# Post-LayerNorm two-layer stack with latent attention, linear recurrence and two FFNs

A Trainium2 kernel in raw Bass, and a series of changes to it. Each change is traced through the code, then its result is given.

The kernel runs a first layer of causal latent attention and a low-rank feed-forward block, then a second layer with a spectrally normalized recurrence and a gated feed-forward block. Attention goes in `NQ` periods of one quad of four heads each, with 11 score tiles per period; queries and keys are split into bf16 parts that travel through the DRAM buffers `q_rows` and `k_rows` into a four-slot ring. TensorE computes two score passes and the value product, VectorE takes row maxima, ScalarE takes exponentials, and gpsimd applies the causal mask. The single PSUM bank `bank_misc` serves the side jobs of the periods in the numbered order that `misc_uses` gives, with `s_mf` counting fills and `s_mr` counting frees. All cross-engine order comes from explicit semaphores, with counts that are either constants or linear in the loop index.

## The inputs

The reference program's inputs, by name, type and shape:

~~~text
L0_attn_x: float32 [8, 512, 128]
L0_attn_W_DKV: float32 [128, 32]
L0_attn_W_UK: float32 [32, 128]
L0_attn_W_UV: float32 [32, 128]
L0_attn_W_UQ: float32 [128, 128]
L0_attn_W_O: float32 [128, 128]
L0_ffn_U1: float32 [128, 32]
L0_ffn_V1: float32 [32, 512]
L0_ffn_b1: float32 [512]
L0_ffn_U2: float32 [512, 32]
L0_ffn_V2: float32 [32, 128]
L0_ffn_b2: float32 [128]
L1_attn_W_A: float32 [128, 128]
L1_attn_W_B: float32 [128, 128]
L1_attn_W_C: float32 [128, 128]
L1_ffn_w_gate: int32 [384, 128]
L1_ffn_w_up: int32 [384, 128]
L1_ffn_w_down: int32 [128, 384]
~~~

## The kernel

This version passes the check below. Parts that the changes do not touch are left out, as marked.

~~~python
from contextlib import ExitStack
import concourse.bass as bass
from concourse import mybir
F32 = mybir.dt.float32
BF16 = mybir.dt.bfloat16
I32 = mybir.dt.int32
ALU = mybir.AluOpType
ACT = mybir.ActivationFunctionType
AX_X = mybir.AxisListType.X
P = 128
SEQ = 512
BLK = SEQ // P
HEADS, HD = 16, 8
HPQ = 4
QUADS = HEADS // HPQ
LAT = 32
RANK = 32
TERMS = 6
ROWS = TERMS * HD
Q_PARTS = (0, 0, 0, 1, 1, 2)
K_PARTS = (0, 1, 2, 0, 1, 0)
RING = 4
MASKED = -1e30
EPS_LN = 1e-5
EPS_NORM = 1e-12
POWER_ITERS = 10
CH = 16
LN_SLOTS = 4
GUESS = float(0x5F3759DF)
DEQUANT = 1.0 / 127.0
def bass_postln_stack(nc, x_in, w_dkv, w_uk, w_uv, w_uq, w_o, u1, v1, b1, u2, v2, b2,
                      w_a, w_b, w_c, w_gate, w_up, w_down, out):
    B = x_in.shape[0]
    FF = v1.shape[1]
    FC = FF // P
    HID = w_gate.shape[0]
    HC = HID // P
    NQ = B * QUADS
    NG = B * SEQ // P // 4
    NB = B * SEQ // CH // P
    SCALE = 1.0 / HD ** 0.5
    TILES = [(j, h, 1, P * (BLK - j)) for j in (0, 1) for h in range(4)]
    TILES += [(2, 0, 2, 2 * P), (2, 2, 2, 2 * P), (3, 0, 4, P)]
    NT = len(TILES)
    P_OFF = [0]
    for j in range(BLK):
        P_OFF.append(P_OFF[-1] + HPQ * P * (BLK - j))
    q_rows = nc.dram_tensor("q_rows", [2, HEADS, ROWS + 2, SEQ], BF16, kind="Internal").ap()
    k_rows = nc.dram_tensor("k_rows", [2, HEADS, ROWS + 2, SEQ], BF16, kind="Internal").ap()
    with ExitStack() as ctx:
        def sb(name, shape, dt=F32):
            return ctx.enter_context(nc.sbuf_tensor(name, shape, dt))
        def sem(name):
            return ctx.enter_context(nc.semaphore(name))
        bank_s1 = ctx.enter_context(nc.psum_tensor("bank_s1", [P, 3, 512], F32))
        bank_s2 = ctx.enter_context(nc.psum_tensor("bank_s2", [P, 3, 512], F32))
        bank_ctx = ctx.enter_context(nc.psum_tensor("bank_ctx", [P, 512], F32))
        bank_misc = ctx.enter_context(nc.psum_tensor("bank_misc", [P, 512], F32))
# ... lines 59 to 149 left out
        s_u0 = sem("start_vector_set")
        s_nch = sem("norm_steps")
        s_scaled = sem("matrices_scaled")
        s_mf = sem("misc_filled")
        s_mr = sem("misc_freed")
        s_hi = sem("high_parts_ready")
        s_mid = [sem("query_mid_parts_ready"), sem("key_mid_parts_ready")]
        s_low = sem("low_parts_ready")
        s_v = sem("values_ready")
        s_qw = sem("query_parts_written")
        s_kw = sem("key_parts_written")
        s_qk = [sem(f"quad_loaded_{i}") for i in range(RING)]
        s_s1 = sem("s1_tiles_done")
# ... lines 163 to 196 left out
        N_HALF = 2 * POWER_ITERS + 1
        SPEC_RES = {1: 0, 2: 1, 3: 2, 5: 3, 6: 4, 7: 5}
        SPEC_PRE, SPEC_PER = 3, 6
        NSTEP = 15
        def spectral_at(n):
            if n == 0:
                return 2
            if n == 25:
                return N_HALF
            if 1 <= n <= 24 and n % 8 in SPEC_RES:
                return SPEC_PRE + SPEC_PER * ((n - 1) // 8) + SPEC_RES[n % 8]
            return None
        LATE_USES = [("U0", 25, 10), ("U1", 26, 0), ("W0", 26, 4), ("W1", 26, 8), ("W2", 27, 8)]
        LATE_USES += [(f"P{k}", 27 + k // 2, (0, 10)[k % 2]) for k in range(8)]
        G_STEPS = {"G0": (0, 1, 27, 4), "G1": (1, 2, 28, 4), "G2": (2, 4, 29, 4), "G3": (4, 8, 30, 4),
                   "G4": (8, 12, 31, 0), "G5": (12, 16, 31, 4)}
        LATE_USES += [(name, g[2], g[3]) for name, g in G_STEPS.items()]
        LATE_USES.append(("X1", 31, 10))
        def misc_uses(n):
            uses = []
            if n >= 1:
                uses.append(("T1", (5, 7, 6, 7)[n % QUADS]))
            if n + 1 < NQ:
                uses.append(("T2", 2))
            if spectral_at(n) is not None:
                uses += [("SA", 0 if n else 4), ("SB", 4 if n else 6)]
            for name, period, slot in LATE_USES:
                if period == n:
                    uses.append((name, slot))
            b, r = divmod(n, QUADS)
            if r == 0 and b >= 1:
                uses.append(("T3", 8))
            if r == 0 and b + 1 < B:
                uses.append(("K", 0))
            if r == 1 and b + 1 < B:
                uses.append(("V", 9))
            if r == 2 and b + 2 < B:
                uses += [("X", 8), ("C", 10)]
            if r == 3 and b + 2 < B:
                uses.append(("Q", 9))
            return sorted(uses, key=lambda u: u[1])
        U_X0, U_Q0, U_C0, U_K0, U_WT, U_SA0, U_SB0, U_X1, U_Q1, U_V0, U_C1, U_SA1, U_T2, U_SB1 = range(1, 15)
        misc_base = [U_SB1]
        for n in range(NQ):
            misc_base.append(misc_base[-1] + len(misc_uses(n)))
        PER_LOOP = misc_base[17] - misc_base[9]
        X1_USE = misc_base[NQ - 1] + [name for name, _ in misc_uses(NQ - 1)].index("X1") + 1
        LOOPS = (NQ - 8) // 8
        class Period:
            def __init__(self, base, it=None):
                self.base, self.it = base, it
                self.uses = [name for name, _ in misc_uses(base)]
# ... lines 249 to 251 left out
            def k(self, per, plus=0):
                static = self.base * per + plus
                return static if self.it is None else self.it * (8 * per) + static
            def b(self, per, plus=0):
                static = self.base // QUADS * per + plus
                return static if self.it is None else self.it * (2 * per) + static
            def half(self):
                h = spectral_at(self.base)
                return h, (lambda per, plus: h * per + plus if self.it is None
                           else self.it * (SPEC_PER * per) + h * per + plus)
            def misc(self, name):
                static = misc_base[self.base] + self.uses.index(name) + 1
                return static if self.it is None else self.it * PER_LOOP + static
            def last_static(self):
                return self.base
        def run_periods(eng, period):
            period(Period(0))
            with eng.Fori(0, LOOPS) as it:
                for base in range(1, 9):
                    period(Period(base, it))
            for base in range(8 * LOOPS + 1, NQ):
                period(Period(base))
# ... lines 274 to 284 left out
        LAST = NG - 1
        EARLY_LN = {(NQ - 2, 5): ("moments", 1, 0), (NQ - 2, 9): ("moments", 1, 1),
# ... lines 287 to 289 left out
        TAIL_LN = [("norm", 1, 2), ("norm", 1, 3)]
# ... lines 291 to 309 left out
        FINAL_LN = [("roots", 4, LAST), ("norm", 4, LAST)]
        LN_STEPS = list(EARLY_LN.values()) + TAIL_LN + [step for steps in DENSE1_LN for step in steps]
        LN_STEPS += [step for parts_ in DENSE2_LN for steps in parts_ for step in steps] + FINAL_LN
        MOMENTS = [step[1:] for step in LN_STEPS if step[0] == "moments"]
        NORMS = [step[1:] for step in LN_STEPS if step[0] == "norm"]
        DVE_ROOTS = [(1, 0), (1, 1), (3, 0), (4, LAST)]
        POOL_ROOTS = [item for item in MOMENTS if item not in DVE_ROOTS]
# ... lines 317 to 320 left out
        CHAIN = {}
# ... lines 322 to 329 left out
        CHAIN_ORDER = [CHAIN[at] for at in sorted(CHAIN)]
        LEVELS = 5
        def chain_count(op):
            return CHAIN_ORDER.index(op) + 1
        TRANSPOSES = []
# ... lines 335 to 371 left out
        def roots_ready(eng, which, j):
            if (which, j) in DVE_ROOTS:
                eng.wait_ge(s_rstd["dve"], DVE_ROOTS.index((which, j)) + 1)
            else:
                eng.wait_ge(s_rstd["pool"], POOL_ROOTS.index((which, j)) + 1)
        block = ctx.enter_context(nc.Block())
        SD = 16 * TERMS
        @block.sync
        def _(sp):
            sp.dma_start(x_nat[:, :, :], x_dram[0]).then_inc(s_x, 16)
            for dst, src in ((wuq_sb[:, :], w_uq), (wdkv_sb[:, :], w_dkv)):
                sp.dma_start(dst, src).then_inc(s_wq, 16)
            sp.wait_ge(s_wpad, 2)
            for j in range(4):
                r = slice(32 * j, 32 * j + 32)
                sp.dma_start(wuk_pad[r, j, :], w_uk).then_inc(s_wkv, 16)
                sp.dma_start(wuv_pad[r, j, :], w_uv).then_inc(s_wkv, 16)
            def write_part(which, seq_par, part):
                rows, of_term, written = ((q_rows, Q_PARTS, s_qw), (k_rows, K_PARTS, s_kw))[which]
                for t in range(TERMS):
                    if of_term[t] == part:
                        sp.dma_start(rows[seq_par, :, t * HD:(t + 1) * HD, :],
                                     parts[:, which, part, :]).then_inc(written, 16)
            def write_rows(which, seq_par, count):
                sp.wait_ge(s_low, count)
                for part in range(3):
                    write_part(which, seq_par, part)
            def load_quad(slot, seq_par, quad, written):
                sp.wait_ge(s_qw, written)
                sp.wait_ge(s_kw, written)
                heads = slice(HPQ * quad, HPQ * quad + HPQ)
                sp.dma_start(q_ring[0:ROWS + 2, slot, :, :],
                             q_rows[seq_par, heads].rearrange("h r n -> r h n")).then_inc(s_qk[slot], 16)
                sp.dma_start(k_ring[0:ROWS + 2, slot, :, :],
                             k_rows[seq_par, heads].rearrange("h r n -> r h n")).then_inc(s_qk[slot], 16)
            def place_max(slot, use):
                sp.wait_ge(s_mr, use)
                for part in range(2):
                    sp.dma_start(q_ring[ROWS + part:ROWS + part + 1, slot, :, :],
                                 max_rows[BLK * HPQ * part:BLK * HPQ * (part + 1), :]).then_inc(s_mdma, 16)
            sp.wait_ge(s_mf, U_X0)
            sp.dma_start(x_nat[:, :, :], x_dram[1]).then_inc(s_x, 16)
            for which in range(2):
                for part, (ready, count) in enumerate(((s_hi, which + 1), (s_mid[which], 1), (s_low, which + 1))):
                    sp.wait_ge(ready, count)
                    write_part(which, 0, part)
            sp.wait_ge(s_ring0, 2)
            sp.wait_ge(s_rowi, 16 * 4)
            load_quad(0, 0, 0, SD)
            load_quad(1, 0, 1, SD)
            load_quad(2, 0, 2, SD)
            place_max(0, U_T2)
            write_rows(0, 1, 3)
            def value(v):
                return v if isinstance(v, int) else sp.to_reg(v)
            def period(n):
                r4, r8 = n.base % QUADS, n.base % 8
                s2_done = value(n.k(NT))
                ahead = (n.base + 3) // QUADS - n.base // QUADS
                written = value(n.b(SD, SD * (1 + ahead)))
                max_use = value(n.misc("T2")) if n.base + 1 < NQ else None
                keys_low, queries_low = value(n.b(2, 4)), value(n.b(2, 3))
                if n.base + 3 < NQ:
                    if n.base >= 1:
                        sp.wait_ge(s_ring0, 2)
                        sp.wait_ge(s_s2, s2_done)
                    load_quad((r4 + 3) % RING, ((r8 + 3) % 8) // 4, (r4 + 3) % QUADS, written)
                if n.base + 1 < NQ:
                    place_max((r4 + 1) % RING, max_use)
                if "K" in n.uses and n.base >= 1:
                    write_rows(0, (r8 // 4 + 1) % 2, queries_low)
                if "K" in n.uses:
                    write_rows(1, (r8 // 4 + 1) % 2, keys_low)
                if r4 == 1 and n.base // QUADS + 2 < B:
                    src = x_dram[n.base // QUADS + 2] if n.it is None else \
                        x_dram[bass.ds(n.b(1, 2), 1)].rearrange("a p k d -> (a p) k d")
                    sp.dma_start(x_nat[:, :, :], src).then_inc(s_x, 16)
            run_periods(sp, period)
            for j, (l4, g) in enumerate(groups):
                sp.wait_ge(s_ln, norm_count(4, j))
                sp.dma_start(out_dram[g][:, 4 * l4:4 * l4 + 4, :],
                             xtok[:, g, 4 * l4:4 * l4 + 4, :]).then_inc(s_out, 16)
            sp.wait_ge(s_out, 16 * NG)
        rest_dmas = 0
        @block.gpsimd
        def _(pool):
            nc.gpsimd.memset(ones[:, :], 1.0).then_inc(s_pset, 1)
            pool.wait_ge(s_pset, 1)
            nc.gpsimd.affine_select(out=ident[:, :], in_=ones[:, :], compare_op=ALU.is_equal, fill=0.0,
                                    base=0, pattern=[[1, P]], channel_multiplier=-1).then_inc(s_ident, 1)
            nc.gpsimd.memset(wuk_pad[:, :, :], 0.0).then_inc(s_wpad, 1)
            nc.gpsimd.memset(wuv_pad[:, :, :], 0.0).then_inc(s_wpad, 1)
            nc.gpsimd.memset(causal[:, :], 0.0).then_inc(s_pset, 1)
            pool.wait_ge(s_pset, 2)
            nc.gpsimd.affine_select(out=causal[:, :], in_=causal[:, :], compare_op=ALU.is_ge, fill=MASKED,
                                    base=0, pattern=[[-1, P]], channel_multiplier=1).then_inc(s_ident, 1)
            pool.wait_ge(s_ident, 1)
            nc.gpsimd.tensor_copy(ident_bf[:, :], ident[:, :]).then_inc(s_ident, 1)
            for n, w in enumerate((w_a, w_b, w_c)):
                pool.dma_start(w_nat[:, n, :], w).then_inc(s_wabc, 16)
            pool.wait_ge(s_fill, 2)
            for seq_par in range(2):
                for i, rows in enumerate((q_rows, k_rows)):
                    pool.dma_start(rows[seq_par, :, ROWS:ROWS + 2, :], filler[:, i, :, :]).then_inc(s_rowi, 16)
            nc.gpsimd.memset(k_ring[:, :, :, :].rearrange("p s h n -> p (s h n)").bitcast(F32), 0.0).then_inc(s_ring0, 1)
            def value(v):
                return v if isinstance(v, int) else pool.to_reg(v)
            def load(dst, src):
                nonlocal rest_dmas
                pool.dma_start(dst, src).then_inc(s_w, 16)
                rest_dmas += 1
            def load_rest():
                load(b2_all[:, :, :], b2.rearrange("(a c d) -> a c d", a=1, c=1).to_broadcast([P, 4, P]))
                pool.wait_ge(s_wpad, 3)
                for j in range(4):
                    load(v2_pad[32 * j:32 * j + 32, j, :], v2)
                load(v1_sb[:, :], v1)
                load(wo_sb[:, :], w_o)
                load(u1_sb[:, :], u1)
                load(u2_sb[:, :, :], u2.rearrange("(c p) r -> p c r", p=P))
                with nc.allow_non_contiguous_dma(reason="512 biases, once"):
                    load(b1_sb[:, :], b1.rearrange("(c p) -> p c", p=P))
                load(wi[:, 0:HC, :], w_gate.rearrange("(c p) d -> p c d", p=P))
                load(wi[:, HC:2 * HC, :], w_up.rearrange("(c p) d -> p c d", p=P))
                load(wi[:, 2 * HC:3 * HC, :], w_down.rearrange("d (c h) -> d c h", h=P))
                for g in range(NB):
                    pool.dma_start(xtok[:, g, :, :], x_tok_dram[g]).then_inc(s_xtok, 16)
            def low_part(which, count):
                pool.wait_ge(s_mid[which], count)
                nc.gpsimd.tensor_tensor(parts[:, which, 2, :], rest[:, which, :], parts[:, which, 1, :],
                                        ALU.subtract).then_inc(s_low, 1)
            nc.gpsimd.memset(v2_pad[:, :, :], 0.0).then_inc(s_wpad, 1)
            load_rest()
            low_part(0, 2)
            def mask(n, j):
                exps = value(n.k(NT, (4, 8, 10, 11)[j]))
                pool.wait_ge(s_pset, 2)
                pool.wait_ge(s_exp, exps)
                blk = probs[:, n.base % 2, P_OFF[j]:P_OFF[j + 1]].rearrange("p (h c) -> p h c", h=HPQ)[:, :, 0:P]
                nc.gpsimd.affine_select(out=blk, in_=blk, compare_op=ALU.is_ge, fill=0.0, base=0,
                                        pattern=[[0, HPQ], [1, P]], channel_multiplier=-1).then_inc(s_msk, 1)
            def pool_roots(step):
                if step[0] == "moments" and step[1:] in POOL_ROOTS:
                    ln_roots(pool, nc.gpsimd, "pool", *step[1:])
            def period(n):
                if "K" in n.uses:
                    low_part(1, n.b(1, 2))
                mask(n, 0)
                mask(n, 1)
                mask(n, 2)
                mask(n, 3)
                if n.base == NQ - 1:
                    pool_roots(("moments", 1, 2))
                    pool_roots(("moments", 1, 3))
                if n.base == 25:
                    pool.wait_ge(s_w, 16 * rest_dmas)
                    nc.gpsimd.tensor_scalar(wf[:, :, :], wi[:, :, :], DEQUANT, None, ALU.mult).then_inc(s_wi, 1)
                if "Q" in n.uses:
                    use = n.misc("Q") if n.it is None else pool.to_reg(n.misc("Q"))
                    pool.wait_ge(s_pset, 2)
                    pool.wait_ge(s_mr, use)
                    nc.gpsimd.tensor_copy(parts[:, 0, 1, :], rest[:, 0, :]).then_inc(s_mid[0], 1)
                    low_part(0, n.b(1, 3))
            run_periods(pool, period)
            for j in range(NG):
                if j == 0:
                    pool.wait_ge(s_mf, X1_USE)
                else:
                    pool.wait_ge(s_tp, transpose_count(1, j))
                l4, g = groups[j]
                x4 = xtok[:, g, 4 * l4:4 * l4 + 4, :]
                nc.gpsimd.tensor_tensor(x4, x4, b2_all[:, :, :], ALU.add).then_inc(s_b2, 1)
                for step in DENSE1_LN[j]:
                    pool_roots(step)
# ... lines 546 to 550 left out
        def _(act):
            def copy_x(use):
                act.wait_ge(s_mf, use)
                nc.scalar.activation(xT[:, :], bank_misc[:, :], ACT.Copy).then_inc(s_mr, 1)
            def copy_high(which, use, written):
                act.wait_ge(s_mf, use)
                if written is not None:
                    act.wait_ge(s_kw if which else s_qw, written)
                nc.scalar.activation(parts[:, which, 0, :], bank_misc[:, :], ACT.Copy).then_inc(s_hi, 1)
            def copy_latent(use):
                act.wait_ge(s_mf, use)
                nc.scalar.activation(latT[:, :], bank_misc[:, 0:P], ACT.Copy).then_inc(s_mr, 1)
            def copy_v(par, use):
                act.wait_ge(s_mf, use)
                nc.scalar.activation(v_aug[:, par, :, :, 0:HD],
                                     bank_misc[:, :].rearrange("p (k h d) -> p k h d", k=BLK, h=HEADS),
                                     ACT.Copy).then_inc(s_mr, 1)
            def copy_max_rows(use, placed):
                act.wait_ge(s_mf, use)
                if placed is not None:
                    act.wait_ge(s_mdma, placed)
                nc.scalar.activation(max_rows[:, :], misc_bf[0:2 * BLK * HPQ, 0:P], ACT.Copy).then_inc(s_mr, 1)
            copy_x(U_X0)
            copy_high(0, U_Q0, None)
# ... lines 575 to 580 left out
            copy_max_rows(U_T2, None)
            def copy_ctx(count):
                act.wait_ge(s_pv, count)
                nc.scalar.activation(ctx_sb[:, :], bank_ctx[:, :], ACT.Copy).then_inc(s_cx, 1)
            def period(n):
                r8 = n.base % 8
                for t, (j, h0, heads, cols) in enumerate(TILES):
                    act.wait_ge(s_s2, n.k(NT, t + 1))
                    dst = probs[:, n.base % 2, P_OFF[j] + h0 * cols:P_OFF[j] + (h0 + heads) * cols]
                    nc.scalar.activation(dst.rearrange("p (h c) -> p h c", h=heads),
                                         score_tile(bank_s2, t, heads, cols), ACT.Exp,
                                         scale=SCALE).then_inc(s_exp, 1)
                    if t == 3 and n.base >= 1:
                        copy_ctx(n.k(1))
                    for name in n.slots.get(t, []):
                        if name == "T2":
                            copy_max_rows(n.misc("T2"), n.k(32, 32))
                        elif name == "K":
                            copy_high(1, n.misc("K"), n.b(SD, SD))
                        elif name == "V":
                            copy_v((r8 // 4 + 1) % 2, n.misc("V"))
                        elif name == "X":
                            copy_x(n.misc("X"))
                        elif name == "Q":
                            copy_high(0, n.misc("Q"), n.b(SD, 2 * SD))
                        elif name == "C":
                            copy_latent(n.misc("C"))
                        elif name == "X1":
                            act.wait_ge(s_mf, X1_USE)
                            nc.scalar.activation(x1T[:, 0, :, :], bank_misc[:, :].rearrange("p (i c) -> p i c", i=4),
                                                 ACT.Copy).then_inc(s_mr, 1)
            run_periods(act, period)
            copy_ctx(NQ)
            bank4 = bank_misc[:, :].rearrange("p (i c) -> p i c", i=4)
            def copy_transposed(which, j):
# ... lines 616 to 627 left out
                nc.scalar.activation(dst, bank4, ACT.Copy).then_inc(s_tc, 1)
            def chain(phase, it, s):
                op = CHAIN.get((phase, it, s))
                if op is not None and op[0] == "step":
# ... lines 632 to 664 left out
        def _(dve):
            nc.vector.memset(u_vec[:, :], 1.0 / P ** 0.5).then_inc(s_u0, 1)
            nc.vector.memset(filler[:, 0, :, :], 0.0).then_inc(s_fill, 1)
            nc.vector.memset(filler[:, 1, :, :], 1.0).then_inc(s_fill, 1)
            nc.vector.memset(carry_in[:, :, 0:1], 0.0).then_inc(s_ci, 1)
            nc.vector.memset(v_aug[:, :, :, :, HD:HD + 1], 1.0).then_inc(s_vset, 1)
            nc.vector.memset(q_ring[:, :, :, :], 0.0).then_inc(s_ring0, 1)
            def spectral_steps(even, use_a, use_b, k, places):
                dst = v_vec if even else u_vec
                def copy_product():
                    dve.wait_ge(s_mf, use_a)
                    nc.vector.tensor_copy(raw[:, :], bank_misc[:, 0:3]).then_inc(s_mr, 1)
                def square():
                    dve.wait_ge(s_mr, use_a)
                    nc.vector.tensor_tensor(sq[:, :], raw[:, :], raw[:, :], ALU.mult).then_inc(s_nch, 1)
                def first_guess():
                    dve.wait_ge(s_mf, use_b)
                    nc.vector.tensor_scalar(root[:, :], bank_misc[:, 0:3].bitcast(I32), -0.5, float(0x5F3759DF),
                                            ALU.mult, ALU.add).then_inc(s_nch, 1)
                def minus_half():
                    nc.vector.tensor_scalar(mhalf[:, :], bank_misc[:, 0:3], -0.5, None, ALU.mult).then_inc(s_mr, 1)
                def newton(i):
                    def first():
                        dve.wait_ge(s_nch, k(2 + 3 * i))
                        if i == 0:
                            dve.wait_ge(s_mr, use_b)
                        nc.vector.tensor_tensor(t1[:, :], rootf, mhalf[:, :], ALU.mult).then_inc(s_nch, 1)
                    def second():
                        dve.wait_ge(s_nch, k(3 + 3 * i))
                        nc.vector.tensor_tensor(t2[:, :], t1[:, :], rootf, ALU.mult).then_inc(s_nch, 1)
                    def third():
                        dve.wait_ge(s_nch, k(4 + 3 * i))
                        nc.vector.scalar_tensor_tensor(out=rootf, in0=t2[:, :], scalar=1.5, in1=rootf,
                                                       op0=ALU.add, op1=ALU.mult).then_inc(s_nch, 1)
                    return [first, second, third]
                def eps_factor():
                    dve.wait_ge(s_nch, k(11))
                    nc.vector.tensor_scalar(t2[:, :], rootf, EPS_NORM, 1.0, ALU.mult, ALU.add).then_inc(s_nch, 1)
                def unit():
                    nc.vector.tensor_tensor(t1[:, :], raw[:, :], rootf, ALU.mult).then_inc(s_nch, 1)
                def invert():
                    dve.wait_ge(s_nch, k(12))
                    nc.vector.reciprocal(t2[:, :], t2[:, :]).then_inc(s_nch, 1)
                def scale():
                    dve.wait_ge(s_nch, k(14))
                    nc.vector.tensor_tensor(dst[:, :], t1[:, :], t2[:, :], ALU.mult).then_inc(s_nch, 1)
                steps = [copy_product, square, first_guess, minus_half, *newton(0), *newton(1), *newton(2),
                         eps_factor, unit, invert, scale]
                by_slot = {}
                for slot, some in places:
                    by_slot[slot], steps = steps[:some], steps[some:]
                return by_slot
            PLACES = ((1, 2), (4, 2), (5, 2), (6, 2), (7, 2), (8, 3), (9, 4))
            PLACES_PERIOD_0 = ((4, 2), (6, 4), (7, 4), (8, 4), (9, 3))
            def pre_spectral(h, use_a, use_b):
                return spectral_steps(h % 2 == 0, use_a, use_b, lambda i: NSTEP * h + i, PLACES)
            def sigma_steps(use_a, use_b):
                def copy_product():
                    dve.wait_ge(s_mf, use_a)
                    nc.vector.tensor_copy(raw[:, :], bank_misc[:, 0:3]).then_inc(s_mr, 1)
                def product():
                    dve.wait_ge(s_mr, use_a)
                    nc.vector.tensor_tensor(sq[:, :], raw[:, :], u_vec[:, :], ALU.mult).then_inc(s_nch, 1)
                def invert():
                    dve.wait_ge(s_mf, use_b)
                    nc.vector.reciprocal(rsig[:, :], bank_misc[:, 0:3]).then_inc(s_mr, 1)
                return {1: [copy_product], 2: [product], 5: [invert]}
            def scale_matrices(use_b):
                dve.wait_ge(s_mr, use_b)
                for i in range(3):
                    for w in (w_nat, w_tr):
                        nc.vector.tensor_scalar(w[:, i, :], w[:, i, :], rsig[:, i:i + 1], None,
                                                ALU.mult).then_inc(s_scaled, 1)
            def late_copy(name, use):
                dve.wait_ge(s_mf, use)
                k = int(name[1])
                if name == "U0":
                    nc.vector.tensor_copy(u1T[:, :], bank_misc[0:RANK, 0:P]).then_inc(s_mr, 1)
                    return
                if name[0] == "U":
                    dst, cols = w1[:, :].rearrange("p (i c) -> p i c", i=FC), FC
                elif name[0] == "W":
                    first, some = 4 * k, min(4, 3 * HC - 4 * k)
                    dst, cols = wT[:, first:first + some, :], some
                elif name[0] == "P":
                    dst, cols = pw[:, k, :, :], 2
                else:
                    first, end, _, _ = G_STEPS[name]
                    dst, cols = capow[:, first:end, :], end - first
                nc.vector.tensor_copy(dst, bank_misc[:, 0:cols * P].rearrange("p (i c) -> p i c", i=cols)
                                      ).then_inc(s_mr, 1)
            def split(which, use, count, low_done, mid=True):
                dve.wait_ge(s_mf, use)
                dve.wait_ge(s_hi, count)
                if low_done is not None:
                    dve.wait_ge(s_low, low_done)
                nc.vector.tensor_tensor(rest[:, which, :], bank_misc[:, :], parts[:, which, 0, :],
                                        ALU.subtract).then_inc(s_mr, 1)
                if mid:
                    dve.wait_ge(s_mr, use)
                    nc.vector.tensor_copy(parts[:, which, 1, :], rest[:, which, :]).then_inc(s_mid[which], 1)
            def first_low(which):
                dve.wait_ge(s_mid[which], 1)
                nc.vector.tensor_tensor(parts[:, which, 2, :], rest[:, which, :], parts[:, which, 1, :],
                                        ALU.subtract).then_inc(s_low, 1)
            def reduce_tile(n_k, par, t, jhhc):
                j, h0, heads, cols = jhhc
                dve.wait_ge(s_s1, n_k)
                nc.vector.tensor_reduce(row_max[:, par, h0:h0 + heads, BLK - 1 - j], score_tile(bank_s1, t, heads, cols),
                                        AX_X, ALU.max).then_inc(s_max, 1)
# ... lines 775 to 788 left out
            nc.vector.tensor_copy(w_tr[:, :, :], bank_misc[:, 0:3 * P].rearrange("p (i c) -> p i c", i=3)
                                  ).then_inc(s_mr, 1)
            for steps in pre_spectral(0, U_SA0, U_SB0).values():
                for step in steps:
# ... lines 793 to 802 left out
            def normalize_ctx(quad, use, quads_done):
# ... lines 804 to 808 left out
                nc.vector.tensor_tensor(dst.rearrange("p k (h d) -> p k h d", h=HPQ), v[:, :, :, 0:HD],
                                        rsum[:, :, :].unsqueeze(3).to_broadcast([P, BLK, HPQ, HD]),
                                        ALU.mult).then_inc(s_mr, 1)
            def store_ctxT(use, dst):
                dve.wait_ge(s_mf, use)
                nc.vector.tensor_copy(dst, bank_misc[:, :]).then_inc(s_mr, 1)
            def ln_step(step, which, j):
                k = moments_count(which, j) - 1
# ... lines 817 to 849 left out
            def period(n):
                r4 = n.base % QUADS
                if n.base + 1 < NQ:
                    negate_max((n.base + 1) % 2, n.k(1, 2))
                steps = {}
                h, at = n.half()
                if h == N_HALF:
                    steps = sigma_steps(n.misc("SA"), n.misc("SB"))
                elif h is not None:
                    steps = spectral_steps(h % 2 == 0, n.misc("SA"), n.misc("SB"), lambda i: at(NSTEP, i),
                                           PLACES if n.base else PLACES_PERIOD_0)
                if n.base == 26:
                    scale_matrices(Period(25).misc("SB"))
                for t in range(NT):
                    if n.base + 2 < NQ:
                        reduce_tile(n.k(NT, 2 * NT + t + 1), n.base % 2, t, TILES[t])
                    for step in steps.get(t, []):
                        step()
                    for name in n.slots.get(t, []):
                        if name == "T1":
                            normalize_ctx((r4 - 1) % QUADS, n.misc("T1"), n.k(1))
                        elif name == "T3":
                            dst = ctxT[:, (n.base // QUADS - 1) * SEQ:(n.base // QUADS) * SEQ] if n.it is None \
                                else ctxT[:, bass.ds(n.b(SEQ, -SEQ), SEQ)]
                            store_ctxT(n.misc("T3"), dst)
                        elif name == "K":
                            split(1, n.misc("K"), n.b(2, 4), n.b(2, 2))
                        elif name == "Q":
                            split(0, n.misc("Q"), n.b(2, 5), n.b(2, 3), mid=False)
                        elif name[0] in "UWPG":
                            late_copy(name, n.misc(name))
                    if (n.base, t) in EARLY_LN:
                        ln_step(*EARLY_LN[(n.base, t)])
            run_periods(dve, period)
            normalize_ctx(QUADS - 1, misc_base[-1] + 1, NQ)
            store_ctxT(misc_base[-1] + 2, ctxT[:, (B - 1) * SEQ:B * SEQ])
            NC = SEQ // CH
            def chain(phase, it, s):
                op = CHAIN.get((phase, it, s))
                if op is None or op[0] == "step":
# ... lines 890 to 931 left out
        def _(pe):
            mm, tr = nc.tensor.matmul, nc.tensor.transpose
            def use_misc(count):
                if not (isinstance(count, int) and count == 1):
                    pe.wait_ge(s_mr, count - 1)
            def project_x(use, loaded):
                use_misc(use)
                pe.wait_ge(s_x, loaded)
                for i in range(BLK):
                    last = tr(bank_misc[:, i * P:(i + 1) * P], x_nat[:, i, :], ident[:, :])
                last.then_inc(s_mf, 1)
            def project_q(use):
                use_misc(use)
                mm(bank_misc[:, :], wuq_sb[:, :], xT[:, :], start=True, stop=True).then_inc(s_mf, 1)
            def project_latent(use):
                use_misc(use)
# ... lines 948 to 956 left out
            def project_v(use):
                use_misc(use)
                mm(bank_misc[:, :], latT[:, :], wuv_pad[:, :, :].rearrange("p i d -> p (i d)"),
                   start=True, stop=True).then_inc(s_mf, 1)
            def s1_tile(slot, t, freed, loaded):
                j, h0, heads, cols = TILES[t]
# ... lines 963 to 984 left out
            def pv_block(n, j, back):
                base = n.base - back
                masked = n.k(4, j + 1 - 4 * back)
                pe.wait_ge(s_msk, masked)
                if n.base == 0 and j == 0:
                    pe.wait_ge(s_ctx0, 1)
                    pe.wait_ge(s_vset, 1)
                if j == 0 and base >= 1:
                    pe.wait_ge(s_cx, n.k(1))
                if j == 0 and base % QUADS == 0:
                    uses_v = v_use(n)
                    pe.wait_ge(s_mr, uses_v)
                p_j = probs[:, base % 2, P_OFF[j]:P_OFF[j + 1]].rearrange("p (h c) -> p h c", h=HPQ)
                quad = base % QUADS
                for h in range(HPQ):
                    last = mm(bank_ctx[32 * h:32 * h + HD + 1, j * P:SEQ],
                              v_aug[:, (base // QUADS) % 2, j, quad * HPQ + h, :], p_j[:, h, :],
                              start=(j == 0), stop=(j == BLK - 1))
                if j == BLK - 1:
                    last.then_inc(s_pv, 1)
# ... lines 1005 to 1069 left out
            def out_proj(j):
                l4, g = groups[j]
                if g == 1:
                    pe.wait_ge(s_mr, misc_base[-1] + 2)
                if j == 0:
                    pe.wait_ge(s_max, NQ * NT)
                elif j >= 3:
                    pe.wait_ge(s_res, moments_count(1, 0 if j == 3 else j - 1))
                for i in range(4):
                    first = g * CH * P + 4 * l4 + i
                    last = mm(bank_s1[:, j if j < 3 else 0, i * P:(i + 1) * P],
                              ctxT[:, first:first + CH * (P - 1) + 1:CH], wo_sb[:, :], start=True, stop=True)
                last.then_inc(s_y, 1)
# ... lines 1083 to 1096 left out
            project_k(U_K0)
            pe.wait_ge(s_wabc, 48)
            use_misc(U_WT)
            for i in range(3):
# ... lines 1101 to 1124 left out
            def period(n):
                slot = n.base % RING
                h, at = n.half()
                for t in range(NT):
                    k = freed_before(t)
                    s2_tile(slot, t, n.k(NT, k) if n.base * NT + k > 0 else None, n.k(32, 32))
                    if "SA" in n.slots.get(t, []):
                        spectral_product(h % 2 == 0, 0, n.misc("SA"), at(NSTEP, 0))
                    if "SA" in n.slots.get(t - 1, []):
                        spectral_product(h % 2 == 0, 2, None, None)
                    if n.base + 2 < NQ:
                        s1_tile((slot + 2) % RING, t, n.k(NT, 2 * NT + k), n.b(32, 32 * (1 + (n.base % QUADS + 2) // RING)))
                    if t == 1 and n.base >= 1:
                        pv_block(n, 2, 1)
                        pv_block(n, 3, 1)
                    for name in n.slots.get(t, []):
                        if name == "T1":
                            transpose_ctx(n.misc("T1"), n.k(1))
                        elif name == "T2":
                            transpose_max((n.base + 1) % 2, n.misc("T2"), n.k(1, 2))
                        elif name == "T3":
                            transpose_ctx_n(n.misc("T3"))
                        elif name == "K":
                            project_k(n.misc("K"))
                        elif name == "V":
                            project_v(n.misc("V"))
                        elif name == "X":
                            project_x(n.misc("X"), n.b(16, 48))
                        elif name == "Q":
                            project_q(n.misc("Q"))
                        elif name == "C":
                            project_latent(n.misc("C"))
                        elif name == "SA":
                            spectral_product(h % 2 == 0, 1, None, None)
                        elif name == "SB":
                            spectral_sum(n.misc("SB"), at(NSTEP, 1))
                        elif name[0] in "UWPG" or name == "X1":
                            late_use(name, n.misc(name))
                    if (n.base, t + 1) in EARLY_LN and EARLY_LN[(n.base, t + 1)][0] == "moments":
                        out_proj(EARLY_LN[(n.base, t + 1)][2])
                    if t == 7:
                        pv_block(n, 0, 0)
                    if t == 10:
                        pv_block(n, 1, 0)
            run_periods(pe, period)
            end = Period(NQ - 1)
            end.base = NQ
            pv_block(end, 2, 1)
            pv_block(end, 3, 1)
            def transpose_x(which, j):
                k = transpose_count(which, j)
                if k == 1:
                    pe.wait_ge(s_mr, misc_base[-1] + 2)
                else:
                    pe.wait_ge(s_tc, k - 1)
                transpose_tiles(which, j, s_tp)
            def chain(phase, it, s):
                op = CHAIN.get((phase, it, s))
                if op is None:
# ... lines 1184 to 1218 left out
            for j in range(NG):
                for c in range(FC):
                    k = FC * j + c
                    if k == 0:
                        pe.wait_ge(s_exp, NQ * NT)
                        pe.wait_ge(s_mr, X1_USE)
                    elif k >= 3:
                        pe.wait_ge(s_gelu, k - 2)
                    if c == 0 and j >= 1:
                        pe.wait_ge(s_tc, transpose_count(1, j))
                    mm(bank_s2[:, k % 3, :], w1[:, c * P:(c + 1) * P], x1T[:, j % 2, :, :].rearrange("p i c -> p (i c)"),
                       start=True, stop=True).then_inc(s_v1, 1)
                    chain(1, j, c)
                    if k == 0:
# ... lines 1233 to 1263 left out
                mm(bank_ctx[:, :], low2T[:, :], v2_pad[:, :, :].rearrange("p i d -> p (i d)"),
                   start=True, stop=True).then_inc(s_v2, 1)
                chain(1, j, 6)
            for j in range(NG):
                pe.wait_ge(s_tc, transpose_count(3, j))
                for c in range(HC):
                    i = HC * j + c
                    if i >= 2:
                        pe.wait_ge(s_sil, i - 1)
                    mm(bank_s2[:, i % 2, :], wT[:, c, :], x3T[:, j % 2, :], start=True, stop=True).then_inc(s_gu, 1)
                    chain(2, j, 2 * c)
                    if i == 1:
# ... lines 1276 to 1298 left out
_INS = ['L0_attn_x', 'L0_attn_W_DKV', 'L0_attn_W_UK', 'L0_attn_W_UV', 'L0_attn_W_UQ', 'L0_attn_W_O',
        'L0_ffn_U1', 'L0_ffn_V1', 'L0_ffn_b1', 'L0_ffn_U2', 'L0_ffn_V2', 'L0_ffn_b2',
        'L1_attn_W_A', 'L1_attn_W_B', 'L1_attn_W_C', 'L1_ffn_w_gate', 'L1_ffn_w_up', 'L1_ffn_w_down']
def kernel(**inputs):
# ... lines 1303 to 1308 left out
    for name in _INS:
        a = _np.ascontiguousarray(inputs[name])
        arrays[f"in_{name}_dram"] = a
        args.append(nc.dram_tensor(f"in_{name}_dram", a.shape, _mybir.dt.from_np(a.dtype), kind="ExternalInput").ap())
    x = inputs['L0_attn_x']
    out = nc.dram_tensor("out_0_dram", x.shape, _mybir.dt.float32, kind="ExternalOutput").ap()
# ... lines 1315 to 1318 left out
~~~

## The check

Each version is built for the chip and then run in the instruction-level simulator with its race detector on. The run must end, and the outputs must be finite and agree with the reference within bounds. A version can fail by a data race (a PSUM bank conflict among them), a semaphore race, a deadlock, NaN or inf, wrong values, a read of memory that it has not written, or a refusal by the build. The simulator fills memory that was never written with NaN and refuses most reads of bytes that still belong to an earlier tile.

## Change 1, to the kernel above

~~~diff
--- before.py
+++ after.py
@@ -153,7 +153,7 @@
         s_mf = sem("misc_filled")
         s_mr = sem("misc_freed")
         s_hi = sem("high_parts_ready")
-        s_mid = [sem("query_mid_parts_ready"), sem("key_mid_parts_ready")]
+        s_mid = sem("mid_parts_ready")
         s_low = sem("low_parts_ready")
         s_v = sem("values_ready")
         s_qw = sem("query_parts_written")
@@ -229,7 +229,7 @@
             if r == 0 and b + 1 < B:
                 uses.append(("K", 0))
             if r == 1 and b + 1 < B:
-                uses.append(("V", 9))
+                uses.append(("V", 8))
             if r == 2 and b + 2 < B:
                 uses += [("X", 8), ("C", 10)]
             if r == 3 and b + 2 < B:
@@ -412,8 +412,8 @@
             sp.wait_ge(s_mf, U_X0)
             sp.dma_start(x_nat[:, :, :], x_dram[1]).then_inc(s_x, 16)
             for which in range(2):
-                for part, (ready, count) in enumerate(((s_hi, which + 1), (s_mid[which], 1), (s_low, which + 1))):
-                    sp.wait_ge(ready, count)
+                for part, ready in enumerate((s_hi, s_mid, s_low)):
+                    sp.wait_ge(ready, which + 1)
                     write_part(which, 0, part)
             sp.wait_ge(s_ring0, 2)
             sp.wait_ge(s_rowi, 16 * 4)
@@ -497,12 +497,12 @@
                 for g in range(NB):
                     pool.dma_start(xtok[:, g, :, :], x_tok_dram[g]).then_inc(s_xtok, 16)
             def low_part(which, count):
-                pool.wait_ge(s_mid[which], count)
+                pool.wait_ge(s_mid, count)
                 nc.gpsimd.tensor_tensor(parts[:, which, 2, :], rest[:, which, :], parts[:, which, 1, :],
                                         ALU.subtract).then_inc(s_low, 1)
             nc.gpsimd.memset(v2_pad[:, :, :], 0.0).then_inc(s_wpad, 1)
             load_rest()
-            low_part(0, 2)
+            low_part(0, 3)
             def mask(n, j):
                 exps = value(n.k(NT, (4, 8, 10, 11)[j]))
                 pool.wait_ge(s_pset, 2)
@@ -515,7 +515,7 @@
                     ln_roots(pool, nc.gpsimd, "pool", *step[1:])
             def period(n):
                 if "K" in n.uses:
-                    low_part(1, n.b(1, 2))
+                    low_part(1, n.b(2, 4))
                 mask(n, 0)
                 mask(n, 1)
                 mask(n, 2)
@@ -527,11 +527,7 @@
                     pool.wait_ge(s_w, 16 * rest_dmas)
                     nc.gpsimd.tensor_scalar(wf[:, :, :], wi[:, :, :], DEQUANT, None, ALU.mult).then_inc(s_wi, 1)
                 if "Q" in n.uses:
-                    use = n.misc("Q") if n.it is None else pool.to_reg(n.misc("Q"))
-                    pool.wait_ge(s_pset, 2)
-                    pool.wait_ge(s_mr, use)
-                    nc.gpsimd.tensor_copy(parts[:, 0, 1, :], rest[:, 0, :]).then_inc(s_mid[0], 1)
-                    low_part(0, n.b(1, 3))
+                    low_part(0, n.b(2, 5))
             run_periods(pool, period)
             for j in range(NG):
                 if j == 0:
@@ -753,18 +749,17 @@
                     dst, cols = capow[:, first:end, :], end - first
                 nc.vector.tensor_copy(dst, bank_misc[:, 0:cols * P].rearrange("p (i c) -> p i c", i=cols)
                                       ).then_inc(s_mr, 1)
-            def split(which, use, count, low_done, mid=True):
+            def split(which, use, count, low_done):
                 dve.wait_ge(s_mf, use)
                 dve.wait_ge(s_hi, count)
                 if low_done is not None:
                     dve.wait_ge(s_low, low_done)
                 nc.vector.tensor_tensor(rest[:, which, :], bank_misc[:, :], parts[:, which, 0, :],
                                         ALU.subtract).then_inc(s_mr, 1)
-                if mid:
-                    dve.wait_ge(s_mr, use)
-                    nc.vector.tensor_copy(parts[:, which, 1, :], rest[:, which, :]).then_inc(s_mid[which], 1)
+                dve.wait_ge(s_mr, use)
+                nc.vector.tensor_copy(parts[:, which, 1, :], rest[:, which, :]).then_inc(s_mid, 1)
             def first_low(which):
-                dve.wait_ge(s_mid[which], 1)
+                dve.wait_ge(s_mid, which + 1)
                 nc.vector.tensor_tensor(parts[:, which, 2, :], rest[:, which, :], parts[:, which, 1, :],
                                         ALU.subtract).then_inc(s_low, 1)
             def reduce_tile(n_k, par, t, jhhc):
@@ -875,7 +870,7 @@
                         elif name == "K":
                             split(1, n.misc("K"), n.b(2, 4), n.b(2, 2))
                         elif name == "Q":
-                            split(0, n.misc("Q"), n.b(2, 5), n.b(2, 3), mid=False)
+                            split(0, n.misc("Q"), n.b(2, 5), n.b(2, 3))
                         elif name[0] in "UWPG":
                             late_copy(name, n.misc(name))
                     if (n.base, t) in EARLY_LN:
~~~

The change merges the two `s_mid` semaphores into one, moves the later query mid-part copies from `low_part`'s engine to `split` on VectorE, and places V in slot 8. Two things are to be checked: whether each threshold on the shared `s_mid` is reached only after the mid copy it stands for, and whether `parts[:, 0, 1, :]` is rewritten only after the stores reading it have landed.

VectorE's `split` is now the only code that increments `s_mid`. Bank uses `U_Q0` = 2, `U_K0` = 4 and `U_Q1` = 9 order its first three copies, which bring 1, 2 and 3. Period 4b then adds a K copy, count 2b+4, and period 4b+3 a Q copy, count 2b+5. The waits are `which + 1`, `low_part(0, 3)`, `n.b(2, 4)` and `n.b(2, 5)`, the same numbers. The Trainium skill ("PSUM — Partial Sum Buffer") calls VectorE's queue strict FIFO, so each count stands for its own copy.

The Q `split` waits for `s_hi` at `n.b(2, 5)`. ScalarE gives that count in `copy_high`, after waiting for `s_qw` at `n.b(SD, 2 * SD)` = 96(b+2), and six stores of 16 make 96 per sequence. All stores of sequences 0 to b+1 that read `parts[:, 0, 1, :]` have therefore landed. The other reader, `low_part`, is covered by `s_low` at `n.b(2, 3)`.

In periods with r = 1, T1 sits in slot 7 and no use but V lies in slots 8 and 9, so V keeps its number.

Verdict: it passes the check.

Result: the version passed the check.

## Change 2, on top of change 1

~~~diff
--- before.py
+++ after.py
@@ -219,7 +219,7 @@
             if n + 1 < NQ:
                 uses.append(("T2", 2))
             if spectral_at(n) is not None:
-                uses += [("SA", 0 if n else 4), ("SB", 4 if n else 6)]
+                uses += [("SA", 0 if n else 4), ("SB", 4 if n else 7)]
             for name, period, slot in LATE_USES:
                 if period == n:
                     uses.append((name, slot))
@@ -233,7 +233,7 @@
             if r == 2 and b + 2 < B:
                 uses += [("X", 8), ("C", 10)]
             if r == 3 and b + 2 < B:
-                uses.append(("Q", 9))
+                uses.append(("Q", 8))
             return sorted(uses, key=lambda u: u[1])
         U_X0, U_Q0, U_C0, U_K0, U_WT, U_SA0, U_SB0, U_X1, U_Q1, U_V0, U_C1, U_SA1, U_T2, U_SB1 = range(1, 15)
         misc_base = [U_SB1]
@@ -386,6 +386,15 @@
                 r = slice(32 * j, 32 * j + 32)
                 sp.dma_start(wuk_pad[r, j, :], w_uk).then_inc(s_wkv, 16)
                 sp.dma_start(wuv_pad[r, j, :], w_uv).then_inc(s_wkv, 16)
+            for n, w in enumerate((w_a, w_b, w_c)):
+                sp.dma_start(w_nat[:, n, :], w).then_inc(s_wabc, 16)
+            sp.wait_ge(s_fill, 2)
+            for seq_par in range(2):
+                for i, rows in enumerate((q_rows, k_rows)):
+                    sp.dma_start(rows[seq_par, :, ROWS:ROWS + 2, :], filler[:, i, :, :]).then_inc(s_rowi, 16)
+            def load_x(batch, uses):
+                sp.wait_ge(s_mf, uses)
+                sp.dma_start(x_nat[:, :, :], x_dram[batch]).then_inc(s_x, 16)
             def write_part(which, seq_par, part):
                 rows, of_term, written = ((q_rows, Q_PARTS, s_qw), (k_rows, K_PARTS, s_kw))[which]
                 for t in range(TERMS):
@@ -420,8 +429,8 @@
             load_quad(0, 0, 0, SD)
             load_quad(1, 0, 1, SD)
             load_quad(2, 0, 2, SD)
+            write_rows(0, 1, 3)
             place_max(0, U_T2)
-            write_rows(0, 1, 3)
             def value(v):
                 return v if isinstance(v, int) else sp.to_reg(v)
             def period(n):
@@ -467,12 +476,6 @@
                                     base=0, pattern=[[-1, P]], channel_multiplier=1).then_inc(s_ident, 1)
             pool.wait_ge(s_ident, 1)
             nc.gpsimd.tensor_copy(ident_bf[:, :], ident[:, :]).then_inc(s_ident, 1)
-            for n, w in enumerate((w_a, w_b, w_c)):
-                pool.dma_start(w_nat[:, n, :], w).then_inc(s_wabc, 16)
-            pool.wait_ge(s_fill, 2)
-            for seq_par in range(2):
-                for i, rows in enumerate((q_rows, k_rows)):
-                    pool.dma_start(rows[seq_par, :, ROWS:ROWS + 2, :], filler[:, i, :, :]).then_inc(s_rowi, 16)
             nc.gpsimd.memset(k_ring[:, :, :, :].rearrange("p s h n -> p (s h n)").bitcast(F32), 0.0).then_inc(s_ring0, 1)
             def value(v):
                 return v if isinstance(v, int) else pool.to_reg(v)
@@ -711,7 +714,7 @@
                     by_slot[slot], steps = steps[:some], steps[some:]
                 return by_slot
             PLACES = ((1, 2), (4, 2), (5, 2), (6, 2), (7, 2), (8, 3), (9, 4))
-            PLACES_PERIOD_0 = ((4, 2), (6, 4), (7, 4), (8, 4), (9, 3))
+            PLACES_PERIOD_0 = ((4, 1), (5, 1), (7, 2), (8, 4), (9, 4), (10, 5))
             def pre_spectral(h, use_a, use_b):
                 return spectral_steps(h % 2 == 0, use_a, use_b, lambda i: NSTEP * h + i, PLACES)
             def sigma_steps(use_a, use_b):
~~~

The change issues the `w_nat` loads and `filler` stores from the sync engine, swaps `write_rows` with `place_max`, and moves Q, SB and the period 0 steps. Two things are to be checked: whether `s_low` can reach 3 without the `place_max` that now follows, and whether `PLACES_PERIOD_0` holds every step in an order that meets `spectral_product` and `spectral_sum`.

`write_rows(0, 1, 3)` waits for `s_low` at 3. The third increment is `low_part(0, 3)`, behind `s_mid` at 3, which VectorE gives after bank use `U_Q1` = 9. Use 9 needs use `U_X1` = 8, whose `x_nat` load the sync block issues earlier. `place_max(0, U_T2)` awaits use 13 and supplies only `s_mdma`; the first `copy_max_rows(U_T2, None)` does not await it. So `s_low` reaches 3 without it. The moved transfers still give 3 × 16 = 48 on `s_wabc` and 4 × 16 = 64 on `s_rowi`, and `s_fill` comes from two VectorE memsets that wait for nothing.

`PLACES_PERIOD_0` sums to 1+1+2+4+4+5 = 17, and `steps` holds 4+9+4 = 17. `copy_product` stands in slot 4 with SA. `square`, in slot 5, brings `s_nch` to 31, the `at(NSTEP, 1)` that slot 7 hands to `spectral_sum` for h = 2. `first_guess` follows in slot 7. `scale`, in slot 10 of `NT` = 11, brings 45, which period 1 hands to `spectral_product` for h = 3.

Q in slot 8 still follows T1 in slot 7.

Verdict: it passes the check.

Result: the version passed the check.

## Change 3, on top of change 2

~~~diff
--- before.py
+++ after.py
@@ -229,11 +229,11 @@
             if r == 0 and b + 1 < B:
                 uses.append(("K", 0))
             if r == 1 and b + 1 < B:
-                uses.append(("V", 8))
+                uses.append(("V", 9))
             if r == 2 and b + 2 < B:
                 uses += [("X", 8), ("C", 10)]
             if r == 3 and b + 2 < B:
-                uses.append(("Q", 8))
+                uses.append(("Q", 9))
             return sorted(uses, key=lambda u: u[1])
         U_X0, U_Q0, U_C0, U_K0, U_WT, U_SA0, U_SB0, U_X1, U_Q1, U_V0, U_C1, U_SA1, U_T2, U_SB1 = range(1, 15)
         misc_base = [U_SB1]
@@ -418,8 +418,7 @@
                 for part in range(2):
                     sp.dma_start(q_ring[ROWS + part:ROWS + part + 1, slot, :, :],
                                  max_rows[BLK * HPQ * part:BLK * HPQ * (part + 1), :]).then_inc(s_mdma, 16)
-            sp.wait_ge(s_mf, U_X0)
-            sp.dma_start(x_nat[:, :, :], x_dram[1]).then_inc(s_x, 16)
+            load_x(1, U_X0)
             for which in range(2):
                 for part, ready in enumerate((s_hi, s_mid, s_low)):
                     sp.wait_ge(ready, which + 1)
@@ -1162,7 +1161,7 @@
                         out_proj(EARLY_LN[(n.base, t + 1)][2])
                     if t == 7:
                         pv_block(n, 0, 0)
-                    if t == 10:
+                    if t == 9:
                         pv_block(n, 1, 0)
             run_periods(pe, period)
             end = Period(NQ - 1)
~~~

The change returns V and Q to slot 9, issues the second `x_nat` load through `load_x`, and runs `pv_block(n, 1, 0)` after tile 9. Two things are to be checked: whether the `s_msk` count that `pv_block` awaits there depends only on score tiles already issued, and whether the V and Q uses of `bank_misc` keep one order on all engines.

`pv_block(n, 1, 0)` waits for `s_msk` at `n.k(4, 2)` = 4n+2, the increment of `mask(n, 1)`. That mask waits for `s_exp` at 11n+8, the exponentials of score tiles 0 to 7. TensorE issues those tiles at t = 0 to 7, before t = 9. Up to slot 7 ScalarE's side jobs are K in slot 0, T2 in slot 2 and `copy_ctx` at `t == 3`, fed by TensorE work of slots up to 2. On gpsimd only `low_part(1, n.b(2, 4))`, fed by K of slot 0, stands before the masks of a period. The awaited count thus needs nothing behind the wait. With j = 1 the block takes no `s_cx` or `s_mr` wait, and it still follows `pv_block(n, 0, 0)` of t = 7, which opens the accumulation in `bank_ctx`.

V occurs for r = 1 and Q for r = 3; in the periods that hold them T1 is in slot 7 and no other use lies in slots 8 and 9. In slot 9 each remains directly after T1 in the sorted list, with an unchanged number. `use_misc` makes `project_v` and `project_q` wait for T1's free, and ScalarE's copies wait for their own fill count, so one order holds.

`load_x` issues the same wait and load as the two lines it replaces.

Verdict: it passes the check.

Result: the version passed the check.

## Change 4, on top of change 1

~~~diff
--- before.py
+++ after.py
@@ -219,7 +219,7 @@
             if n + 1 < NQ:
                 uses.append(("T2", 2))
             if spectral_at(n) is not None:
-                uses += [("SA", 0 if n else 4), ("SB", 4 if n else 6)]
+                uses += [("SA", 0 if n else 4), ("SB", 4 if n else 7)]
             for name, period, slot in LATE_USES:
                 if period == n:
                     uses.append((name, slot))
@@ -229,7 +229,7 @@
             if r == 0 and b + 1 < B:
                 uses.append(("K", 0))
             if r == 1 and b + 1 < B:
-                uses.append(("V", 8))
+                uses.append(("V", 9))
             if r == 2 and b + 2 < B:
                 uses += [("X", 8), ("C", 10)]
             if r == 3 and b + 2 < B:
@@ -711,7 +711,8 @@
                     by_slot[slot], steps = steps[:some], steps[some:]
                 return by_slot
             PLACES = ((1, 2), (4, 2), (5, 2), (6, 2), (7, 2), (8, 3), (9, 4))
-            PLACES_PERIOD_0 = ((4, 2), (6, 4), (7, 4), (8, 4), (9, 3))
+            PLACES_1 = ((4, 2), (6, 4), (7, 3), (8, 3), (9, 3), (10, 2))
+            PLACES_PERIOD_0 = ((4, 1), (5, 1), (7, 2), (8, 4), (9, 4), (10, 5))
             def pre_spectral(h, use_a, use_b):
                 return spectral_steps(h % 2 == 0, use_a, use_b, lambda i: NSTEP * h + i, PLACES)
             def sigma_steps(use_a, use_b):
@@ -852,7 +853,7 @@
                     steps = sigma_steps(n.misc("SA"), n.misc("SB"))
                 elif h is not None:
                     steps = spectral_steps(h % 2 == 0, n.misc("SA"), n.misc("SB"), lambda i: at(NSTEP, i),
-                                           PLACES if n.base else PLACES_PERIOD_0)
+                                           PLACES_PERIOD_0 if not n.base else PLACES_1 if n.base % 8 == 1 else PLACES)
                 if n.base == 26:
                     scale_matrices(Period(25).misc("SB"))
                 for t in range(NT):
~~~

The change moves V to slot 9 and period 0's SB to slot 7, and gives periods with `n.base % 8 == 1` the step table `PLACES_1`. Two things are to be checked: whether `copy_product` in slot 4 can free SA before the T2 use in slot 2 needs `bank_misc`, and whether `PLACES_PERIOD_0` keeps the steps in line with the `s_nch` counts.

`misc_base` starts at 14, and period 0 adds K, T2, SA and SB, so period 1 gives SA use 19 and T2 use 20. In period 1, SA is in slot 0 and T2 in slot 2. `PLACES_1` begins with `(4, 2)`, so `copy_product`, which alone frees use 19, runs in VectorE's slot 4.

TensorE, at t = 2, has issued three `s1_tile` calls of this period, which makes 22 + 11 + 3 = 36 on `s_s1`. It then needs `bank_misc` for use 20 and waits for `s_mr` at 19, while the count is 18. VectorE must pass `reduce_tile` of slot 3 before slot 4, and that waits for `s_s1` at 11 + 22 + 4 = 37. The 37th comes from TensorE's t = 3, behind its wait. ScalarE stands in `copy_max_rows`, needing `s_mf` at 20. The circle is closed: a deadlock.

`PLACES_PERIOD_0` holds 1+1+2+4+4+5 = 17 steps in their old order, so its `s_nch` counts match. In period 0, T2 in slot 2 precedes SA in slot 4, and that period completes.

Verdict: it deadlocks.

Result: the version deadlocked.

~~~text
DeadlockException: Deadlock detected!
simulate(): machine quiescent with 7 timeline(s) still parked — deadlock:
  Core 0: PE waits for ACT, ACT waits for PE.
  The program has branches, so an instruction said to be still to come may never run.
  Core 0: PE is stuck at I-7985 (FusedRegOps, just before kernel.py:1022): misc_freed (Sem121) is 18 and must be >= 19. ACT I-1455 (Activation, kernel.py:568) would add 1, but comes 1 instruction after I-7962, where ACT is stuck; 78 more instructions would add to it.
  Core 0: ACT is stuck at I-7962 (FusedRegOps, just before kernel.py:568): misc_filled (Sem120) is 19 and must be >= 20. PE I-4897 (Matmult, kernel.py:1030) adds 1 on each pass of its loop, and PE is stuck in that loop at I-7985; 78 more instructions would add to it.
[cut]
~~~
